# Reordering the tensor engine's cross-attention transposes, score matmuls and retention work inside the software-pipelined turn

A Trainium2 kernel in raw Bass, reviewed for correctness before it was run.

## The reference

~~~python
import numpy as np
import jax
import jax.numpy as jnp
def _softmax(x, axis=-1):
    return jax.nn.softmax(x, axis=axis)
def _gelu(x):
    return jax.nn.gelu(x, approximate=True)
def _silu(x):
    return jax.nn.silu(x)
def _sigmoid(x):
    return jax.nn.sigmoid(x)
def _layernorm(x, axis=-1, eps=1e-05):
    m = jnp.mean(x, axis=axis, keepdims=True)
    v = jnp.var(x, axis=axis, keepdims=True)
    return (x - m) / jnp.sqrt(v + eps)
def _scatter_add(tgt, idx, src, axis=0):
    return tgt.at[idx].add(src)
def _segment_sum(src, seg, n):
    return jax.ops.segment_sum(src, seg, n)
kernel_name = 'mk_decoder_preln_d1_seqx_r4_d2cd27'
def setup_inputs(seed: int=0):
    np.random.seed(seed)
    _w = jnp.asarray
    def _rec_inputs():
        import jax
        import jax.numpy as jnp
        _rk = jax.random.key(seed)
        x = 2.818e-05 + 1 * jax.random.normal(jax.random.fold_in(_rk, 1), (16, 256, 256), jnp.float32)
        _lenS = 256 - jax.random.randint(jax.random.fold_in(_rk, 7), (16,), 0, max(1, 256 // 4) + 1, jnp.int32)
        _lenS2 = 256 - jax.random.randint(jax.random.fold_in(_rk, 8), (16,), 0, max(1, 256 // 4) + 1, jnp.int32)
        _ctx_2048P = jax.random.normal(jax.random.fold_in(_rk, 11), (16, 16, 512), jnp.float32)
        _ctx_2048c = jax.random.dirichlet(jax.random.fold_in(_rk, 511), 0.3 * jnp.ones((16,), jnp.float32), (16, 256))
        _ctx_2048t = jnp.einsum('bsk,bkd->bsd', _ctx_2048c, _ctx_2048P)
        _ctx_2048t = _ctx_2048t * jax.lax.rsqrt(jnp.mean(jnp.square(_ctx_2048t)) + 1e-12) * 0.953939
        ctx_2048 = -0.000125008 + 0.999885 * (_ctx_2048t + 0.3 * jax.random.normal(jax.random.fold_in(_rk, 611), (16, 256, 512), jnp.float32))
        _validS = jnp.arange(256)[None, :] < _lenS[:, None]
        _validS2 = jnp.arange(256)[None, :] < _lenS2[:, None]
        _causal = jnp.tril(jnp.ones((256, 256), dtype=bool))
        mask_BxS2_fk1 = jnp.where(jnp.broadcast_to(_validS2[:, :], (16, 256)), 1.0, 0.0).astype(jnp.float32)
        return (x, ctx_2048, mask_BxS2_fk1)
    x, ctx_2048, mask_BxS2_fk1 = _rec_inputs()
    def _L0_attn_setup():
        import jax, jax.numpy as jnp
        import numpy as np
        B, T, HS = (2, 512, 256)
        QK, VD, NH = (256, 512, 8)
        HD_QK, HD_V = (QK // NH, VD // NH)
        SCALE_BASE = 512.0
        EPS = 1e-05
        def _xpos(q, k, offset=0):
            L, D = (q.shape[1], q.shape[-1])
            half = D // 2
            scale_vec = (jnp.arange(0, D, 2, dtype=jnp.float32) + 0.4 * D) / (1.4 * D)
            pos = jnp.arange(L + offset, dtype=jnp.float32)
            scale = scale_vec[None, :] ** (pos[:, None] / SCALE_BASE)
            inv_freq = 1.0 / 10000.0 ** (jnp.arange(half, dtype=jnp.float32) / half)
            sinus = pos[:, None] * inv_freq[None, :]
            sin, cos = (jnp.sin(sinus), jnp.cos(sinus))
            scale, sin, cos = (scale[-L:], sin[-L:], cos[-L:])
            def dup(m):
                return jnp.repeat(m, 2, axis=-1)
            def rot(x):
                x1, x2 = (x[..., ::2], x[..., 1::2])
                return jnp.stack((-x2, x1), axis=-1).reshape(x.shape)
            def apply(x, s):
                return x * dup(cos * s) + rot(x) * dup(sin * s)
            return (apply(q, scale), apply(k, 1.0 / scale))
        def _reference_tuple_inner(hidden_states, w_qkv, w_gated, w_proj, decay):
            Bsz, L, _ = hidden_states.shape
            qkv = hidden_states @ w_qkv.T
            q, k, v = (qkv[..., :QK], qkv[..., QK:2 * QK], qkv[..., 2 * QK:])
            q, k = _xpos(q, k)
            q = q.reshape(Bsz, L, NH, HD_QK).transpose(0, 2, 1, 3)
            k = k.reshape(Bsz, L, NH, HD_QK).transpose(0, 2, 1, 3)
            v = v.reshape(Bsz, L, NH, HD_V).transpose(0, 2, 1, 3)
            idx = jnp.arange(L)
            expo = idx[:, None] - idx[None, :]
            causal = expo >= 0
            dm = jnp.where(causal[None], decay[:, None, None] ** jnp.where(causal, expo, 0).astype(jnp.float32)[None], 0.0)
            scale = HD_QK ** (-0.5)
            retention = jnp.einsum('bhtd,bhsd->bhts', q, k) * scale * dm[None]
            out = jnp.einsum('bhts,bhsv->bhtv', retention, v)
            curr_kv = jnp.einsum('bhsd,bhsv,hs->bhdv', k, v, dm[:, -1, :])
            x = out.transpose(0, 2, 1, 3).reshape(Bsz, L, NH, HD_V)
            mu = x.mean(-1, keepdims=True)
            var = ((x - mu) ** 2).mean(-1, keepdims=True)
            normed = ((x - mu) / jnp.sqrt(var + EPS)).reshape(Bsz, L, VD)
            gate = jax.nn.silu(hidden_states @ w_gated.T)
            y = gate * normed @ w_proj.T
            return (y, curr_kv)
        key = jax.random.key(seed)
        ks = jax.random.split(key, 4)
        hidden_states = jax.random.normal(ks[0], (B, T, HS), dtype=jnp.float32)
        w_qkv = jax.random.normal(ks[1], (2 * QK + VD, HS), dtype=jnp.float32) * 0.02
        w_gated = jax.random.normal(ks[2], (VD, HS), dtype=jnp.float32) * 0.02
        w_proj = jax.random.normal(ks[3], (HS, VD), dtype=jnp.float32) * 0.02
        decay = jnp.asarray(1.0 - np.exp(np.linspace(np.log(1 / 32), np.log(1 / 128), NH)), dtype=jnp.float32)
        return {'hidden_states': hidden_states, 'w_qkv': w_qkv, 'w_gated': w_gated, 'w_proj': w_proj, 'decay': decay}
    _L0_attn_all = _L0_attn_setup()
    _L0_attn_in = {k: v for k, v in _L0_attn_all.items() if k in ('w_qkv', 'w_gated', 'w_proj', 'decay')}
    del _L0_attn_all
    def _L0_xattn_setup():
        import jax, jax.numpy as jnp
        import numpy as np
        B, S, T = (32, 128, 128)
        SRC_SIZE, TGT_SIZE, OUT_SIZE, NUM_HEAD = (512, 256, 256, 8)
        HEAD_DIM = OUT_SIZE // NUM_HEAD
        key = jax.random.key(seed)
        ks = jax.random.split(key, 12)
        src = jax.random.normal(ks[0], (B, S, SRC_SIZE), dtype=jnp.float32)
        tgt = jax.random.normal(ks[1], (B, T, TGT_SIZE), dtype=jnp.float32)
        src_mask = (jax.random.uniform(ks[2], (B, S)) > 0.3).astype(jnp.float32)
        src_mask = src_mask.at[:, 0].set(1.0)
        tgt_mask = (jax.random.uniform(ks[3], (B, T)) > 0.3).astype(jnp.float32)
        tgt_mask = tgt_mask.at[:, 0].set(1.0)
        def lin(k, out_f, in_f):
            return jax.random.normal(k, (out_f, in_f), dtype=jnp.float32) / np.sqrt(in_f)
        W_src = lin(ks[4], 2 * OUT_SIZE, SRC_SIZE)
        b_src = jnp.zeros((2 * OUT_SIZE,), jnp.float32)
        W_tgt = lin(ks[5], OUT_SIZE, TGT_SIZE)
        b_tgt = jnp.zeros((OUT_SIZE,), jnp.float32)
        W_out = lin(ks[6], OUT_SIZE, OUT_SIZE + TGT_SIZE)
        b_out = jnp.zeros((OUT_SIZE,), jnp.float32)
        return {'src': src, 'tgt': tgt, 'src_mask': src_mask, 'tgt_mask': tgt_mask, 'W_src': W_src, 'b_src': b_src, 'W_tgt': W_tgt, 'b_tgt': b_tgt, 'W_out': W_out, 'b_out': b_out}
    _L0_xattn_all = _L0_xattn_setup()
    _L0_xattn_in = {k: v for k, v in _L0_xattn_all.items() if k in ('W_src', 'b_src', 'W_tgt', 'b_tgt', 'W_out', 'b_out')}
    del _L0_xattn_all
    def _L0_ffn_setup():
        import jax, jax.numpy as jnp
        import numpy as np
        B, F, D, H, E, K = (4, 512, 256, 512, 8, 2)
        key = jax.random.key(seed)
        ks = jax.random.split(key, 9)
        sc = lambda k, shape, fan_in: jax.random.normal(k, shape, jnp.float32) * fan_in ** (-0.5)
        return {'x': jax.random.normal(ks[0], (B, F, D), jnp.float32), 'rw1': sc(ks[1], (D, D), D), 'rb1': jnp.zeros((D,), jnp.float32), 'rw2': sc(ks[2], (D, E), D), 'rb2': jnp.zeros((E,), jnp.float32), 'ew1': sc(ks[3], (E, D, H), D), 'eb1': jnp.zeros((E, H), jnp.float32), 'ew2': sc(ks[4], (E, H, D), H), 'eb2': jnp.zeros((E, D), jnp.float32)}
    _L0_ffn_all = _L0_ffn_setup()
    _L0_ffn_in = {k: v for k, v in _L0_ffn_all.items() if k in ('rw1', 'rb1', 'rw2', 'rb2', 'ew1', 'eb1', 'ew2', 'eb2')}
    del _L0_ffn_all
    return {'x': x, 'ctx_2048': ctx_2048, 'mask_BxS2_fk1': mask_BxS2_fk1, 'L0_attn_w_qkv': _L0_attn_in['w_qkv'], 'L0_attn_w_gated': _L0_attn_in['w_gated'], 'L0_attn_w_proj': _L0_attn_in['w_proj'], 'L0_attn_decay': _L0_attn_in['decay'], 'L0_xattn_W_src': _L0_xattn_in['W_src'], 'L0_xattn_b_src': _L0_xattn_in['b_src'], 'L0_xattn_W_tgt': _L0_xattn_in['W_tgt'], 'L0_xattn_b_tgt': _L0_xattn_in['b_tgt'], 'L0_xattn_W_out': _L0_xattn_in['W_out'], 'L0_xattn_b_out': _L0_xattn_in['b_out'], 'L0_ffn_rw1': _L0_ffn_in['rw1'], 'L0_ffn_rb1': _L0_ffn_in['rb1'], 'L0_ffn_rw2': _L0_ffn_in['rw2'], 'L0_ffn_rb2': _L0_ffn_in['rb2'], 'L0_ffn_ew1': _L0_ffn_in['ew1'], 'L0_ffn_eb1': _L0_ffn_in['eb1'], 'L0_ffn_ew2': _L0_ffn_in['ew2'], 'L0_ffn_eb2': _L0_ffn_in['eb2']}
def reference(x, ctx_2048, mask_BxS2_fk1, L0_attn_w_qkv, L0_attn_w_gated, L0_attn_w_proj, L0_attn_decay, L0_xattn_W_src, L0_xattn_b_src, L0_xattn_W_tgt, L0_xattn_b_tgt, L0_xattn_W_out, L0_xattn_b_out, L0_ffn_rw1, L0_ffn_rb1, L0_ffn_rw2, L0_ffn_rb2, L0_ffn_ew1, L0_ffn_eb1, L0_ffn_ew2, L0_ffn_eb2):
    import jax
    import jax.numpy as jnp
    def _L0_attn_ref(hidden_states, w_qkv, w_gated, w_proj, decay):
        import jax, jax.numpy as jnp
        import numpy as np
        B, T, HS = (2, 512, 256)
        QK, VD, NH = (256, 512, 8)
        HD_QK, HD_V = (QK // NH, VD // NH)
        SCALE_BASE = 512.0
        EPS = 1e-05
        def _xpos(q, k, offset=0):
            L, D = (q.shape[1], q.shape[-1])
            half = D // 2
            scale_vec = (jnp.arange(0, D, 2, dtype=jnp.float32) + 0.4 * D) / (1.4 * D)
            pos = jnp.arange(L + offset, dtype=jnp.float32)
            scale = scale_vec[None, :] ** (pos[:, None] / SCALE_BASE)
            inv_freq = 1.0 / 10000.0 ** (jnp.arange(half, dtype=jnp.float32) / half)
            sinus = pos[:, None] * inv_freq[None, :]
            sin, cos = (jnp.sin(sinus), jnp.cos(sinus))
            scale, sin, cos = (scale[-L:], sin[-L:], cos[-L:])
            def dup(m):
                return jnp.repeat(m, 2, axis=-1)
            def rot(x):
                x1, x2 = (x[..., ::2], x[..., 1::2])
                return jnp.stack((-x2, x1), axis=-1).reshape(x.shape)
            def apply(x, s):
                return x * dup(cos * s) + rot(x) * dup(sin * s)
            return (apply(q, scale), apply(k, 1.0 / scale))
        def _reference_tuple_inner(hidden_states, w_qkv, w_gated, w_proj, decay):
            Bsz, L, _ = hidden_states.shape
            qkv = hidden_states @ w_qkv.T
            q, k, v = (qkv[..., :QK], qkv[..., QK:2 * QK], qkv[..., 2 * QK:])
            q, k = _xpos(q, k)
            q = q.reshape(Bsz, L, NH, HD_QK).transpose(0, 2, 1, 3)
            k = k.reshape(Bsz, L, NH, HD_QK).transpose(0, 2, 1, 3)
            v = v.reshape(Bsz, L, NH, HD_V).transpose(0, 2, 1, 3)
            idx = jnp.arange(L)
            expo = idx[:, None] - idx[None, :]
            causal = expo >= 0
            dm = jnp.where(causal[None], decay[:, None, None] ** jnp.where(causal, expo, 0).astype(jnp.float32)[None], 0.0)
            scale = HD_QK ** (-0.5)
            retention = jnp.einsum('bhtd,bhsd->bhts', q, k) * scale * dm[None]
            out = jnp.einsum('bhts,bhsv->bhtv', retention, v)
            curr_kv = jnp.einsum('bhsd,bhsv,hs->bhdv', k, v, dm[:, -1, :])
            x = out.transpose(0, 2, 1, 3).reshape(Bsz, L, NH, HD_V)
            mu = x.mean(-1, keepdims=True)
            var = ((x - mu) ** 2).mean(-1, keepdims=True)
            normed = ((x - mu) / jnp.sqrt(var + EPS)).reshape(Bsz, L, VD)
            gate = jax.nn.silu(hidden_states @ w_gated.T)
            y = gate * normed @ w_proj.T
            return (y, curr_kv)
        return _reference_tuple_inner(hidden_states, w_qkv, w_gated, w_proj, decay)[0]
    def _L0_xattn_ref(src, tgt, src_mask, tgt_mask, W_src, b_src, W_tgt, b_tgt, W_out, b_out):
        import jax, jax.numpy as jnp
        import numpy as np
        B, S, T = (32, 128, 128)
        SRC_SIZE, TGT_SIZE, OUT_SIZE, NUM_HEAD = (512, 256, 256, 8)
        HEAD_DIM = OUT_SIZE // NUM_HEAD
        b, s, _ = src.shape
        t = tgt.shape[1]
        src_trans = jnp.einsum('bsf,of->bso', src, W_src) + b_src
        tgt_trans = jnp.einsum('btf,of->bto', tgt, W_tgt) + b_tgt
        src_trans = src_trans * src_mask[:, :, None]
        tgt_trans = tgt_trans * tgt_mask[:, :, None]
        src_key, src_val = jnp.split(src_trans, 2, axis=2)
        k = src_key.reshape(b, s, NUM_HEAD, HEAD_DIM)
        v = src_val.reshape(b, s, NUM_HEAD, HEAD_DIM)
        q = tgt_trans.reshape(b, t, NUM_HEAD, HEAD_DIM)
        scores = jnp.einsum('bthd,bshd->bhts', q, k) / np.sqrt(HEAD_DIM)
        scores = jnp.where(src_mask[:, None, None, :] == 0, -jnp.inf, scores)
        attn = jax.nn.softmax(scores, axis=-1)
        tgt_update = jnp.einsum('bhts,bshd->bthd', attn, v).reshape(b, t, OUT_SIZE)
        cat_tgt = jnp.concatenate([tgt, tgt_update], axis=2)
        return jnp.einsum('btf,of->bto', cat_tgt, W_out) + b_out
    def _L0_ffn_ref(x, rw1, rb1, rw2, rb2, ew1, eb1, ew2, eb2):
        import jax, jax.numpy as jnp
        import numpy as np
        B, F, D, H, E, K = (4, 512, 256, 512, 8, 2)
        b, f, d = x.shape
        t = x.reshape(b * f, d)
        logits = jax.nn.silu(t @ rw1 + rb1) @ rw2 + rb2
        vals, idx = jax.lax.top_k(logits, K)
        rows = jnp.arange(t.shape[0])[:, None]
        masked = jnp.full_like(logits, -jnp.inf).at[rows, idx].set(vals)
        w = jax.nn.softmax(masked, axis=1)
        eh = jax.nn.silu(jnp.einsum('td,edh->teh', t, ew1) + eb1[None])
        eo = jnp.einsum('teh,ehd->ted', eh, ew2) + eb2[None]
        y = t + jnp.einsum('te,ted->td', w, eo)
        return y.reshape(b, f, d)
    x = x + _L0_attn_ref(_layernorm(x, axis=-1), L0_attn_w_qkv, L0_attn_w_gated, L0_attn_w_proj, L0_attn_decay)
    x = x + _L0_xattn_ref(ctx_2048, _layernorm(x, axis=-1), mask_BxS2_fk1, mask_BxS2_fk1, L0_xattn_W_src, L0_xattn_b_src, L0_xattn_W_tgt, L0_xattn_b_tgt, L0_xattn_W_out, L0_xattn_b_out)
    x = x + _L0_ffn_ref(_layernorm(x, axis=-1), L0_ffn_rw1, L0_ffn_rb1, L0_ffn_rw2, L0_ffn_rb2, L0_ffn_ew1, L0_ffn_eb1, L0_ffn_ew2, L0_ffn_eb2)
    return x
_drawn_inputs = setup_inputs
def setup_inputs(seed=0):
    import zlib
    import numpy as np
    out = dict(_drawn_inputs(seed))
    spreads = {'L0_xattn_b_src': (0.0, 0.1),
     'L0_xattn_b_tgt': (0.0, 0.361),
     'L0_xattn_b_out': (0.0, 0.1),
     'L0_ffn_rb1': (0.0, 0.1),
     'L0_ffn_rb2': (0.0, 0.1),
     'L0_ffn_eb1': (0.0, 0.418),
     'L0_ffn_eb2': (0.0, 0.1)}
    factors = {}
    for name, (base, spread) in spreads.items():
        noise = np.random.default_rng([zlib.crc32(name.encode()), seed]).standard_normal(out[name].shape)
        drawn = base * np.exp(spread * noise) if base else spread * noise
        out[name] = jnp.asarray(drawn.astype(out[name].dtype))
    for name, factor in factors.items():
        out[name] = (out[name] * factor).astype(out[name].dtype)
    return out
~~~

## The kernel before

This version passed the check below.

Parts that the change does not touch are left out, as marked.

~~~python
import concourse.bass as bass
from concourse import mybir
from contextlib import ExitStack
B, T, D, CTX = 16, 256, 256, 512
P = 128
NT = B * T // P
TPB = T // P
KD, KC = D // P, CTX // P
NH = 8
DV = 512 // NH
DH = D // NH
HPG = P // DH
KV = 512 // P
E, H = 8, 512
KH = H // P
SC = T + P
EPS = 1e-5
BANK = 512
NEG = -1e30
R_ITEMS = (["dve"] * 4 + ["act"] * 2 + ["dve", "act"] + ["dve"] * 4 + ["act"] + ["dve"] * 4 + ["dve"] * 3 + ["act"]
           + [None] + ["dve"] * 2)
(R_XT, R_QK, R_G, R_QT, R_KT, R_V, R_S, R_O, R_VAR, R_GT, R_RB) = (
    0, 1, (3, 11), 4, 5, (7, 12), (6, 8, 9, 10, 13, 14, 15, 16), 17, 19, 20, 22)
X_ITEMS = (["dve"] * 3 + ["act"] * 5 + ["act", "dve"] * 2 + ["act"] * 4 + ["act", "dve"] * 2
# ... lines 25 to 27 left out
Z_ITEMS = ["act", "act", "dve", "dve"]
Z_T3, Z_R1, Z_LG, Z_RK = 0, 1, 2, 3
R_BANKS, X_BANKS, Z_BANKS = 3, 4, 1
TOPK = 2
CAP = B * T + P
FT = (TOPK * B * T + E * (P - 1)) // P
FT += -FT % 4
CONSTS = 17
EARLY = 4
ROWS = E * CAP + P
C_ID, C_W, C_E, ROW = D, D + 1, D + 3, D + 4
SCALE = DH ** -0.5
# ... lines 40 to 48 left out
def build(nc, x, ctxT, maskrow, maskcol, wqkT, wvT, wgT, wpT, decay, wsT, bsk, bsv, wtT, bt, woT, bo,
# ... lines 50 to 53 left out
    ALU = mybir.AluOpType
    ACT = mybir.ActivationFunctionType
    AX = mybir.AxisListType
    slot_in = nc.dram_tensor("slot_in", (ROWS, ROW), f32, kind="Internal").ap()
    ctx = ExitStack()
    with ctx:
        def sb(name, shape, dt=f32, stack=None):
            return (stack or ctx).enter_context(nc.sbuf_tensor(name, shape, dt))
        def sem(name):
            return ctx.enter_context(nc.semaphore(name))
        psum = ctx.enter_context(nc.psum_tensor("psum", [P, 8, BANK], f32))
# ... lines 65 to 98 left out
        DM = s1("DM", [P, NH, SC])
        rot_a = s1("rot_a", [P, TPB, 2 * D])
        vc = s1("vc", [P, TPB, 512])
        R = s1("R", [P, NH, SC])
# ... lines 103 to 344 left out
        C_QK, C_G, C_V, C_S, C_T, C_O = 1, 2, 3, 4, 5, 6
# ... lines 346 to 443 left out
        def _(pe):
            def mm(o, l, r, first, last):
                return nc.tensor.matmul(o, l, r, start=first, stop=last)
            PAIRS = ((0, 0), (0, 1), (1, 0))
# ... lines 448 to 471 left out
                    filled("r", last)
            def r_v(b, t, half):
                if half == 0:
                    pe.wait_ge(*r_free(b, R_V[t]))
                for n, (a, w) in enumerate(PAIRS):
                    last = mm(rbank(R_V[t]), xnT[:, a, half, t * P:(t + 1) * P], w_vc[:, w, half, :],
                              half == 0 and n == 0, half == KD - 1 and n == 2)
                if half == KD - 1:
                    filled("r", last)
            def r_g(b, n, half):
                if half == 0:
                    pe.wait_ge(*r_free(b, R_G[n]))
                g = 2 * n + half
                last = product(rbank(R_G[n])[:, half * T:(half + 1) * T], KD,
                               lambda k, a: w_g[:, a, k, g * P:(g + 1) * P], lambda k, a: xnT[:, a, k, :])
                if half == 1:
                    filled("r", last)
            def r_qkt(b):
                pe.wait_ge(rot, TPB * (b + 1))
                for n in range(2):
                    pe.wait_ge(*r_free(b, R_QT + n))
                    filled("r", transpose_rows(rbank(R_QT + n), rot_a[:, :, n * D:(n + 1) * D], KD))
            def r_scores(b, h):
                if h == 0:
                    pe.wait_ge(*r_read(b, R_KT))
                pe.wait_ge(*r_free(b, R_S[h]))
                g, r = h // HPG, DH * (h % HPG)
                o = rbank(R_S[h])
                mm(o[:, 0:T], kT[r:r + DH, g, 0:P], qT[r:r + DH, g, :], True, True)
                filled("r", mm(o[:, T:SC], kT[r:r + DH, g, P:T], qT[r:r + DH, g, P:T], True, True))
            def r_out(b):
                pe.wait_ge(*r_read(b, R_S[-1]))
                pe.wait_ge(*r_read(b, R_V[1]))
                for n in range(2):
                    pe.wait_ge(*r_free(b, R_O + n))
                    for j in range(2):
                        for half in range(2):
                            h = 2 * (2 * n + j) + half
                            o = rbank(R_O + n)[DV * half:DV * (half + 1), j * T:(j + 1) * T]
                            mm(o, vc[:, 0, h * DV:(h + 1) * DV], R[:, h, 0:T], True, False)
                            last = mm(o[:, P:T], vc[:, 1, h * DV:(h + 1) * DV], R[:, h, T:SC], False, True)
                    filled("r", last)
            def r_var(b):
                pe.wait_ge(sq_done, 2 * (b + 1))
                pe.wait_ge(*r_free(b, R_VAR))
                for t in range(TPB):
                    for g in range(KV):
                        last = mm(rbank(R_VAR)[:, t * NH:(t + 1) * NH], sq[:, g, t * P:(t + 1) * P], sel64[:, g, :],
                                  g == 0, g == KV - 1)
                filled("r", last)
            def r_gt(b):
                pe.wait_ge(gr_s, 2 * (b + 1))
                pe.wait_ge(*r_free(b, R_GT))
                for t in range(TPB):
                    last = nc.tensor.transpose(rbank(R_GT)[0:2 * NH, t * P:(t + 1) * P],
                                               gr_parts[:, t].rearrange("p a h -> p (a h)").bitcast(f32), ident[:])
                filled("r", last)
            def r_rb(b):
                pe.wait_ge(*r_read(b, R_GT))
                for n in range(2):
                    pe.wait_ge(*r_free(b, R_RB + n))
                    for j in range(2):
                        last = mm(rbank(R_RB + n)[:, j * T:(j + 1) * T], sel8[:, 2 * n + j, :], gr[:], True, True)
                    filled("r", last)
            def x_y(b):
                pe.wait_ge(*r_read(b, R_RB + 1))
                pe.wait_ge(*x_free(b, X_Y))
                for t in range(TPB):
                    for g in range(KV):
                        last = mm(xbank(X_Y)[:, t * D:(t + 1) * D], gate[:, g, t * P:(t + 1) * P], w_p[:, g, :],
                                  g == 0, g == KV - 1)
                filled("x", last)
            def x_t2(b):
                pe.wait_ge(xn_s[1], TPB * (b + 1))
                pe.wait_ge(*x_free(b, X_T2))
                filled("x", transpose_rows(xbank(X_T2), xn2, KD))
            def x_k(b):
                pe.wait_ge(ctx_lo, b + 1)
                pe.wait_ge(*x_free(b - 1, X_NK))
                for g in range(KD):
                    last = product(xbank(X_NK)[:, g * T:(g + 1) * T], KC,
                                   lambda k, a: w_s[:, a, k, g * P:(g + 1) * P], lambda k, a: ctx_sb[:, a, k, :])
                filled("x", last)
            def x_v(b, t):
                pe.wait_ge(*(x_free(b, X_V1) if t else x_free(b - 1, X_NV)))
                o = xbank(X_V1 if t else X_NV)[:, 0:D]
                product(o, KC, lambda k, a: ctx_sb[:, a, k, t * P:(t + 1) * P], lambda k, a: w_s[:, a, k, D:2 * D],
                        ends=False)
                filled("x", mm(o, ones2[:], b_vo[:, 0:D], False, True))
            def x_q(b):
                pe.wait_ge(*x_read(b, X_T2))
                pe.wait_ge(*x_free(b, X_Q))
                for g in range(KD):
                    last = product(xbank(X_Q)[:, g * T:(g + 1) * T], KD,
                                   lambda k, a: w_t[:, a, k, g * P:(g + 1) * P], lambda k, a: t2T[:, a, k, :])
                filled("x", last)
            def x_scores(b, t, r):
                if t == 0 and r == 0:
                    pe.wait_ge(*x_read(b, X_Q))
                    pe.wait_ge(neg_done, b + 1)
                n = X_S[t][r]
                pe.wait_ge(*x_free(b, n))
                o = xbank(n)
                for g in range(KD):
                    mm(o[:, g * T:(g + 1) * T], q2T[DH * r:DH * (r + 1), g, t * P:(t + 1) * P],
                       k2T[DH * r:DH * (r + 1), g, :], True, False)
                    last = mm(o[:, g * T:(g + 1) * T], ones1b[DH * r:DH * r + 1, :], neg[DH * r:DH * r + 1, :],
                              False, True)
                filled("x", last)
            def x_probs(b, t, r):
                n = X_P[t] + r
                pe.wait_ge(*x_read(b, X_S[t][r]))
                pe.wait_ge(*x_free(b, n))
                for s in range(TPB):
                    for g in range(KD):
                        last = nc.tensor.transpose(xbank(n)[:, (s * KD + g) * P:(s * KD + g + 1) * P],
                                                   pr[:, g * HPG + r, s * P:(s + 1) * P], ident[:])
                filled("x", last)
            def x_u(b):
                pe.wait_ge(ri_s, 2 * (b + 1))
                pe.wait_ge(*x_free(b, X_RS))
                for t in range(TPB):
                    last = nc.tensor.transpose(xbank(X_RS)[0:2 * NH, t * P:(t + 1) * P],
                                               ri_parts[:, t].rearrange("p a h -> p (a h)").bitcast(f32), ident[:])
                filled("x", last)
                pe.wait_ge(*x_read(b, X_P[1] + 2))
                pe.wait_ge(*x_read(b, X_P[1] + 3))
                pe.wait_ge(*x_free(b, X_U))
                for h in range(NH):
                    g, r = h // HPG, DH * (h % HPG)
                    for s in range(TPB):
                        last = mm(xbank(X_U)[r:r + DH, g * T:(g + 1) * T], v2[:, s, h * DH:(h + 1) * DH],
                                  pT[:, s, h, :], s == 0, s == TPB - 1)
                filled("x", last)
            def x_rb(b):
                pe.wait_ge(*x_read(b, X_RS))
                pe.wait_ge(*x_free(b, X_RB))
                for g in range(KD):
                    last = mm(xbank(X_RB)[:, g * T:(g + 1) * T], selh[:, g, :], riT[:], True, True)
                filled("x", last)
            def x_out(b, t):
                if t == 0:
                    pe.wait_ge(uT_lo, b + 1)
                    pe.wait_ge(*x_free(b, X_O))
                o = xbank(X_O)[:, t * D:(t + 1) * D]
                product(o, 2 * KD, lambda k, a: (t2T if k < KD else uT)[:, a, k % KD, t * P:(t + 1) * P],
                        lambda k, a: w_o[:, a, k, :], ends=False)
                last = mm(o, ones2[:], b_vo[:, D:2 * D], False, True)
                if t == TPB - 1:
                    filled("x", last)
            def z_t3(b):
                pe.wait_ge(xn_s[2], TPB * (b + 1))
                pe.wait_ge(*z_free(b, Z_T3))
                filled("z", transpose_rows(zbank, xn3, KD))
            def z_r1(b, g):
                if g == 0:
                    pe.wait_ge(*z_read(b, Z_T3))
                    pe.wait_ge(*z_free(b, Z_R1))
                for k in range(KD):
                    last = mm(zbank[:, g * T:(g + 1) * T], w_r1[:, k, g * P:(g + 1) * P], t3T[:, k, :],
                              k == 0, k == KD - 1)
                if g == KD - 1:
                    filled("z", last)
            def z_lg(b):
                pe.wait_ge(r1_s, b + 1)
                pe.wait_ge(*z_free(b, Z_LG))
                for t in range(TPB):
                    for k in range(KD):
                        last = mm(zbank[:, t * E:(t + 1) * E], r1[:, k, t * P:(t + 1) * P], w_r2[:, k, :],
                                  k == 0, k == KD - 1)
                filled("z", last)
            def z_rank(b):
                pe.wait_ge(pick_s, b + 1)
                pe.wait_ge(*z_free(b, Z_RK))
                o = zbank
                mm(o[:, 0:E], before[:], pick[:, 0, :], True, True)
                mm(o[:, E:2 * E], before[:], pick[:, 1, :], True, False)
                mm(o[:, E:2 * E], onesb[:], pick[:, 0, :], False, True)
                mm(o[:, 2 * E:3 * E], onesb[:], pick[:, 0, :], True, False)
                filled("z", mm(o[:, 2 * E:3 * E], onesb[:], pick[:, 1, :], False, True))
            def turn(i, r, x, z):
                j, k = i - 1, i - 2
                if r: r_xt(i)
                if x: x_v(j, 0)
                if x: x_y(j)
                if z: z_t3(k)
                if r: r_qk(i)
                if z: z_r1(k, 0)
                if x: x_t2(j)
                if z: z_r1(k, 1)
                if r: r_g(i, 0, 0)
                if r: r_g(i, 0, 1)
                if x: x_q(j)
                if z: z_lg(k)
                if x: x_v(j, 1)
                if x: x_scores(j, 0, 0)
                if x: x_scores(j, 0, 1)
                if r: r_qkt(i)
                if x: x_scores(j, 0, 2)
                if r: r_v(i, 0, 0)
                if x: x_scores(j, 0, 3)
                if r: r_scores(i, 0)
                if x: x_probs(j, 0, 0)
                if r: r_v(i, 0, 1)
                if r: r_scores(i, 1)
                if x: x_probs(j, 0, 1)
                if r: r_scores(i, 2)
                if x: x_probs(j, 0, 2)
                if z: z_rank(k)
                if r: r_scores(i, 3)
                if x: x_probs(j, 0, 3)
                if x: x_scores(j, 1, 0)
                if r: r_g(i, 1, 0)
                if x: x_scores(j, 1, 1)
                if r: r_g(i, 1, 1)
                if x: x_scores(j, 1, 2)
                if r: r_v(i, 1, 0)
                if x: x_scores(j, 1, 3)
                if r: r_v(i, 1, 1)
                for h in range(4):
                    if r: r_scores(i, 4 + h)
                    if x: x_probs(j, 1, h)
                if r: r_out(i)
                if x: x_u(j)
                if r: r_var(i)
                if x: x_rb(j)
                if r: x_k(i)
                elif x: pe.drain().then_inc(x_filled, 1)
                if x: x_out(j, 0)
                if r: r_gt(i)
                if x: x_out(j, 1)
                if r: r_rb(i)
            pe.wait_ge(ld["ident"], 16)
            pe.sem_inc(x_filled, X_NK)
            r_xt(0)
            pe.wait_ge(const_lo, C_QK)
            r_qk(0)
            pe.wait_ge(const_lo, C_G)
            r_g(0, 0, 0)
            r_g(0, 0, 1)
            r_qkt(0)
            pe.wait_ge(const_lo, C_V)
            r_v(0, 0, 0)
            r_scores(0, 0)
            r_v(0, 0, 1)
            for h in range(1, 4):
                r_scores(0, h)
            r_g(0, 1, 0)
            r_g(0, 1, 1)
            r_v(0, 1, 0)
            r_v(0, 1, 1)
            for h in range(4, NH):
                r_scores(0, h)
            r_out(0)
            pe.wait_ge(ld["const"], CONSTS * 16)
            r_var(0)
            r_gt(0)
            pe.wait_ge(const_lo, C_S)
            x_k(0)
            pe.drain().then_inc(x_filled, 1)
            pe.wait_ge(bvo_in, 4 * 16)
            pe.wait_ge(sel_s, 2)
            r_rb(0)
            pe.wait_ge(ld["wp"], 16)
            pe.wait_ge(ld["r"], 16)
            pe.wait_ge(const_lo, C_O)
            turn(1, True, True, False)
            with pe.Fori(2, B - 1) as i:
                turn(i, True, True, True)
            turn(B - 1, True, True, True)
            turn(B, False, True, True)
            turn(B + 1, False, False, True)
            pe.drain().then_inc(phase1, 1)
            def turn_rows(i, half, slot):
                pe.wait_ge(xt_in[slot], 16 * (half + 1))
                pe.wait_ge(xT_lo, done(i - 2))
                for k in range(KD):
                    last = nc.tensor.transpose(psum[:, slot, k * P:(k + 1) * P], xt[:, slot, k * P:(k + 1) * P],
                                               ident[:])
                last.then_inc(xT_f, 1)
            def hidden(i, e, slot):
                pe.wait_ge(xT_lo, done(i))
                pe.wait_ge(sil_s, done(i - 2))
                o = psum[:, 2 + slot, :]
                for k in range(KD):
                    for n, (a, w) in enumerate(PAIRS):
                        mm(o, xT[:, slot, a, k * P:(k + 1) * P],
                           w12[:, bass.ds(e, 1), 0, w, k * H:(k + 1) * H].rearrange("p a f -> p (a f)"),
                           k == 0 and n == 0, False)
                mm(o, ones2[:], bias[:, bass.ds(e * H, H)], False, True).then_inc(l1_f, 1)
            def turn_hidden(i, slot):
                pe.wait_ge(sil_s, done(i))
                pe.wait_ge(hT_lo, done(i - 2))
                for k in range(KH):
                    last = nc.tensor.transpose(psum[:, 4 + slot, k * P:(k + 1) * P], hid[:, slot, k * P:(k + 1) * P],
                                               ident[:])
                last.then_inc(hT_f, 1)
            def output(i, e, slot):
                pe.wait_ge(hT_lo, done(i))
                pe.wait_ge(y_s, done(i - 2))
                o = psum[:, 6 + slot, 0:D]
                for k in range(KH):
                    for n, (a, w) in enumerate(PAIRS):
                        mm(o, hT[:, slot, a, k * P:(k + 1) * P],
                           w12[:, bass.ds(e, 1), 1, w, k * D:(k + 1) * D].rearrange("p a f -> p (a f)"),
                           k == 0 and n == 0, False)
                mm(o, ones2[:], bias[:, bass.ds(e * D + E * H, D)], False, True).then_inc(l2_f, 1)
            experts = {}
            def expert(i):
                return pe.value_load(tab[0:1, 0, bass.ds(i, 1)], min_val=0, max_val=E - 1)
            def step(i, half, k, rows=True, out=True, turned=True):
                slot = k % 2
                experts[k] = expert(i)
                e_out = experts[k - 2] if k > 1 else expert(i - 2) if out else None
                if rows:
                    turn_rows(i + 1, half + slot, 1 - slot)
                hidden(i, experts[k], slot)
                if turned:
                    turn_hidden(i - 1, 1 - slot)
                if out:
                    output(i - 2, e_out, slot)
            pe.sem_inc(xT_f, 2)
            pe.sem_inc(l1_f, 2)
            pe.sem_inc(hT_f, 2)
            pe.sem_inc(l2_f, 2)
            pe.wait_ge(tab_s, 4)
            pe.wait_ge(bias_in, 4 * 16)
            turn_rows(0, 0, 0)
            pe.wait_ge(lo_w, 2 * E)
            step(0, 0, 0, out=False, turned=False)
            step(1, 0, 1, out=False)
            step(2, 1, 2)
            step(3, 1, 3)
            with pe.Fori(1, FT // 4 - 1) as turn:
                for k in range(4):
                    step(4 * turn + k, 2 * turn + k // 2, k)
            for k in range(3):
                step(FT - 4 + k, FT // 2 - 2 + k // 2, k)
            step(FT - 1, FT // 2 - 1, 3, rows=False)
            turn_hidden(FT - 1, 1)
            output(FT - 2, expert(FT - 2), 0)
            output(FT - 1, expert(FT - 1), 1)
        @block.vector
        def _(dve):
            V = nc.vector
            def norm_stats(b, n, rows):
                hold(dve)
                for t in range(TPB):
                    V.bn_stats(stats[:, n, t, :], rows[:, t, :]).then_inc(stat[n], 1)
                dve.wait_ge(stat[n], TPB * (b + 1))
                hold(dve)
                for t in range(TPB):
                    V.bn_aggr(mv[:, n, t, :], stats[:, n, t, :]).then_inc(aggr[n], 1)
            def norm_rows(b, n, rows, dst):
                dve.wait_ge(rstd_s[n], b + 1)
                for t in range(TPB):
                    V.tensor_scalar(dst[:, t, :], rows[:, t, :], mv[:, n, t, 0:1], rstd[:, n, t:t + 1],
                                    ALU.subtract, ALU.mult).then_inc(xn_s[n], 1)
            def r_norm1a(b):
                dve.wait_ge(xa_in, 16 * (b + 1))
                norm_stats(b, 0, xa)
            def r_norm1b(b):
                if not isinstance(b, int) or b > 0:
                    dve.wait_ge(r_filled, r_item(b - 1, R_XT))
                norm_rows(b, 0, xa, xn)
            def r_low(b):
                dve.wait_ge(xnT_hi, b + 1)
                V.tensor_tensor(xnT[:, 1].rearrange("p c s -> p (c s)"), rbank(R_XT),
                                xnT[:, 0].rearrange("p c s -> p (c s)").bitcast(f32), ALU.subtract
                                ).then_inc(r_by_dve, 1)
            def r_rotate(b, tiles_):
                for t in tiles_:
                    dve.wait_ge(r_filled, r_item(b, R_QK + t))
                    p = rbank(R_QK + t)
                    V.tensor_tensor(rot_a[:, t, :], p, rc[:, t, :], ALU.mult).then_inc(rotab, 1)
                    pv = p.rearrange("p (h two j) -> p h two j", two=2, j=DH // 2)
                    sv = rs[:, t, :].rearrange("p (h two j) -> p h two j", two=2, j=DH // 2)
                    bv = rot_b[:, t, :].rearrange("p (h two j) -> p h two j", two=2, j=DH // 2)
                    V.tensor_tensor(bv[:, :, 0, :], pv[:, :, 1, :], sv[:, :, 0, :], ALU.mult).then_inc(rotab, 1)
                    V.tensor_tensor(bv[:, :, 1, :], pv[:, :, 0, :], sv[:, :, 1, :], ALU.mult
                                    ).then_inc(r_by_dve, 1)
            def r_gate(b, n):
                dve.wait_ge(th_g, 2 * b + n + 1)
                V.scalar_tensor_tensor(gate[:, 2 * n:2 * n + 2, :].rearrange("p a s -> p (a s)"),
                                       gate[:, 2 * n:2 * n + 2, :].rearrange("p a s -> p (a s)"), 1.0,
                                       rbank(R_G[n]), ALU.add, ALU.mult).then_inc(r_by_dve, 1)
            def r_decay(b, heads):
                for h in heads:
                    dve.wait_ge(r_filled, r_item(b, R_S[h]))
                    V.tensor_tensor(R[:, h, :], rbank(R_S[h])[:, 0:SC], DM[:, h, :], ALU.mult
                                    ).then_inc(r_by_dve, 1)
            def r_z(b):
                for n in range(2):
                    dve.wait_ge(sq_done, 2 * b + n + 1)
                    V.tensor_tensor(gate[:, 2 * n:2 * n + 2, :].rearrange("p a s -> p (a s)"), rbank(R_O + n),
                                    gate[:, 2 * n:2 * n + 2, :].rearrange("p a s -> p (a s)"), ALU.mult
                                    ).then_inc(r_by_dve, 1)
            def r_var(b):
                dve.wait_ge(r_filled, r_item(b, R_VAR))
                V.tensor_scalar(gvt[:].rearrange("p t h -> p (t h)"), rbank(R_VAR)[:, 0:TPB * NH], EPS, 4.0,
                                ALU.add, ALU.mult).then_inc(r_by_dve, 1)
            def r_y(b):
                dve.wait_ge(*r_read(b, R_O + 1))
# ... lines 875 to 902 left out
            def x_max(b, t, rs):
                for r in rs:
# ... lines 905 to 909 left out
                    V.tensor_scalar(nmx[:, t, r::HPG], mx[:, t, r::HPG], -SCALE, None, ALU.mult
                                    ).then_inc(nmx_s, 1)
            def x_probs(b, t, r):
                n = X_P[t] + r
                dve.wait_ge(x_filled, x_item(b, n))
# ... lines 915 to 1006 left out
            def turn(i, r, x, z):
# ... lines 1008 to 1023 left out
                if z: z_pick(k)
                if x: x_probs(j, 0, 1)
                if r: r_decay(i, (2, 3))
                if x: x_probs(j, 0, 3)
                if more: r_norm1a(i + 1)
                if x: x_max(j, 1, (0, 1))
# ... lines 1030 to 1033 left out
                if r: r_decay(i, (4, 5))
                if x: x_probs(j, 1, 1)
                if r: r_decay(i, (6, 7))
                if x: x_rinv(j)
                if x: x_probs(j, 1, 3)
                if r: r_z(i)
                if r: r_var(i)
# ... lines 1041 to 1223 left out
        def _(act):
            A = nc.scalar
# ... lines 1226 to 1266 left out
            def x_exp(b, t, r):
# ... lines 1268 to 1275 left out
                ins.then_inc(x_by_act, 1)
            def x_probs(b, t, r):
                n = X_P[t] + r
                act.wait_ge(x_filled, x_item(b, n))
# ... lines 1280 to 1305 left out
            def turn(i, r, x, z):
# ... lines 1307 to 1321 left out
                if z: z_route(k)
                if x: x_probs(j, 0, 0)
                if x: x_probs(j, 0, 2)
                if r: high_context(i)
                if r: r_g(i, 1)
# ... lines 1327 to 1330 left out
                if x: x_exp(j, 1, 3)
                if x: x_probs(j, 1, 0)
                if x: x_probs(j, 1, 2)
                if r: r_sq(i)
                if x: x_u(j)
# ... lines 1336 to 1427 left out
        def _(pool):
            G = nc.gpsimd
# ... lines 1430 to 1518 left out
def shape_constants():
# ... lines 1520 to 1542 left out
    iota = np.tile(np.arange(E, dtype=f), (P, 1))
    return {"rot_c": rot_c, "rot_s": rot_s, "delta": delta, "ident_in": np.eye(P, dtype=f),
            "sel64_in": sel64, "sel8_in": np.concatenate([sel8, sel8]), "selh_in": np.concatenate([selh, selh]), "iota_in": iota,
            "iota_t_in": np.tile(np.arange(FT, dtype=f), (P, 1)),
            "before_in": np.triu(np.ones((P, P), f), 1),
            "pad_in": np.where(np.arange(ROW)[None, :] == C_ID, B * T + np.arange(P)[:, None], 0).astype(f),
            "parity_in": np.tile(np.arange(FT) % 2, (P, 1)).astype(f),
            "ids_in": np.arange(B * T, dtype=f).reshape(NT, P).T,
            "base_in": np.tile(np.arange(E, dtype=f) * f(CAP), (P, 1))}
def kernel(**inputs):
# ... lines 1553 to 1582 left out
    for name, v in arrays.items():
        v = np.ascontiguousarray(v)
        feed["in_" + name] = v
        args[name] = nc.dram_tensor("in_" + name, v.shape, mb.dt.from_np(v.dtype), kind="ExternalInput").ap()
    args["out"] = nc.dram_tensor("out", (B * T + P, D), mb.dt.float32, kind="ExternalOutput").ap()
# ... lines 1588 to 1591 left out
~~~

## The change

The tensor engine's turn interleaves retention for batch `i`, cross-attention for batch `i-1` and routing for batch `i-2`. The change issues the first probability transposes, `x_probs(j, 0, 0)`, two steps earlier, ahead of the last score group of row tile 0 and the first retention scores. Those transposes depend only on the exponentials of score group (0, 0). The arithmetic, banks and operands stay as they were.

~~~diff
--- before.py
+++ after.py
@@ -668,11 +668,11 @@
                 if x: x_scores(j, 0, 1)
                 if r: r_qkt(i)
                 if x: x_scores(j, 0, 2)
                 if r: r_v(i, 0, 0)
+                if x: x_probs(j, 0, 0)
                 if x: x_scores(j, 0, 3)
                 if r: r_scores(i, 0)
-                if x: x_probs(j, 0, 0)
                 if r: r_v(i, 0, 1)
                 if r: r_scores(i, 1)
                 if x: x_probs(j, 0, 1)
                 if r: r_scores(i, 2)
~~~

## The check

The check is the build for the chip, then a run in the instruction-level simulator with its race detector on. The run must end, and the outputs must be finite and agree with the reference within bounds. The ways it can end:

A. it passes
B. a data race: two accesses to the same memory (SBUF, PSUM or DRAM) that nothing orders, a PSUM bank conflict among them
C. a semaphore race: a wait that different increments can meet, or an increment or clear that is not ordered with a wait and can change what the wait sees
D. deadlock or hang: instructions wait on each other for ever, whether the build finds the cycle, the simulator stops, or the run times out
E. NaN or inf turns up in an output or on the way
F. wrong values: finite, but they differ from the reference by more than the check allows
G. a read of memory that was never written or still holds another tile's data, or an access out of bounds
H. the build refuses the kernel: no space, an operand or instruction that the hardware rules do not allow, or a check of the builder such as low-precision accumulation
I. the chip stops the program with an error

## The review, before the run

**The X ring and `x_filled` (highest risk).** The cross-attention PSUM work runs through a ring of `X_BANKS = 4` banks. Each item has a fixed index, and the tensor engine marks completion with `filled("x", last)`. One counter, `x_filled`, serves every item. A reader waits for the count of its own index, as in `act.wait_ge(x_filled, x_item(b, n))`. The count identifies an item only if the tensor engine fills items in index order.

The visible part of `X_ITEMS` is `["dve"] * 3 + ["act"] * 5 + ["act", "dve"] * 2 + ...`. It fits the old order: Y, T2, Q; then V1 and four score groups; then four probability groups alternating act and dve. Both engines' `x_probs` calls agree with that alternation. So S(0,3) is index 7 and P(0,0) is index 8. `n = X_P[t] + r` requires the P indices to be contiguous, so P(0,0) cannot have taken index 7 with P(0,1) at 9. The diff changes no table.

Let c be the `x_filled` value once S(0,2) is full.
- Before: S(0,3) makes it c+1 and P(0,0) makes it c+2.
- After: P(0,0) makes it c+1 and S(0,3) makes it c+2.
- The readers of S(0,3) still wait for c+1, and the reader of P(0,0) still waits for c+2.

The P(0,0) reader is late but safe. The S(0,3) reader is not. `x_max` on the Vector engine takes the row maximum of S(0,3), and its wait is now met by the transposes of P(0,0). Those went to bank 8 % 4 = 0, while S(0,3) lives in bank 7 % 4 = 3. The tensor engine starts the S(0,3) matmuls right after those transposes, so Vector reads bank 3 while it is being written, or while it still holds V1. Nothing else visible orders that read after the write. `x_exp(j, 0, 3)` follows the same premature count through the maximum. The old order is never restored, so this occurs in every turn with `x` true, first in `turn(1, True, True, False)`.

**Bank reuse.** P(0,0) writes the bank of S(0,0) after `pe.wait_ge(*x_read(b, X_S[t][r]))` and `x_free`. S(0,3) waits for the Scalar engine's release of V1, index 3. The release counters are kept by the readers, whose order is unchanged. These are safe.

**Totals per turn.** The number of `x_filled` increments is unchanged. From P(0,1) onward every index matches its count again, so no drift accumulates across the `Fori`.

**Deadlock.** The tensor engine now blocks on the exponential of S(0,0) before it issues S(0,3) and `r_scores(i, 0)`. That closes a cycle only if Vector must process S(0,3) or `r_decay` of head 0 before it delivers the maxima for S(0,0). `x_max` takes a group of `r` values, and the visible call uses `(0, 1)`. With pairs in row tile 0 as well, the maximum of S(0,0) needs only S(0,0), issued earlier. The calls for row tile 0 are not shown, so a small chance remains.

**The R ring.** `r_v(i, 0, 0)`, `r_scores(i, 0)` and `r_v(i, 0, 1)` keep their relative order, so `r_filled` still matches indices 6 and 7. The half-finished V accumulation sits in its own R bank, and `x_probs` writes only the X banks. This is safe.

**`pr` and `pT`.** P(0,0) reads `pr` heads `g * HPG + 0`, written by the exponentials of S(0,0), for which it waits. Its reader still waits for a later count. This is safe.

**Shapes, dtypes, build rules.** No instruction changes its operands, and matmul flags within each bank are intact. If the race were ignored, the maximum would come from old or mixed contents, finite and possibly harmless after softmax normalisation. The race detector should stop the run before the values matter.

**Least trusted place.** The `x_filled` count that stands for S(0,3), now produced by P(0,0).

Chances: A 2%, B 84%, C 2%, D 8%, E 1%, F 2%, G 1%, H 0%, I 0%.

Forecast: B

## The result

The version failed with a data race.

~~~text
PsumBankConflict: PSUM bank conflict (core 0): DVE READ(psum) and the earlier PE WRITE(psum) both use PSUM bank 6, partitions 0-31, and nothing orders them: the earlier instruction is PE instruction #239 and engine DVE is only synchronized with PE instructions through #235. Two engines may not access one 2048-byte PSUM bank within the same 32-partition quadrant at the same time, reads included and whether or not their bytes overlap (here partitions 0-127 on PE and 0-127 on DVE): the bank is one single-ported RAM per partition and the hardware does not arbitrate. On trn2 the NEFF runs to completion and NRT reports TRAINIUM_NC_ERROR_TYPE_PSUM_COLLISION (NRT_EXEC_COMPLETED_WITH_ERR, code 1004), a colliding read can return corrupted data and a colliding Activation or DVE write is mostly dropped; measured for every pairing of a PE write, an Activation read or write and a DVE read or write in one block, clean across quadrants and across banks. Order the two with a semaphore wait, or put them on different banks. (neuron-cc's scheduler fences such pairs, in a pass concourse does not run; Tile serializes the accesses to each PSUM bank.)
Prior Instruction I-720 :  PE Matmult out=[dt.float32@psum_set+3328:[[4096, 128], [1, 256]]] in=[dt.bfloat16@neg_set+24576:[[256, 1], [1, 256]], dt.bfloat16@ones1b_set+12288:[[128, 1], [1, 128]]] start_tensor_calc=False stop_tensor_calc=True tile_size=(32, 128) tile_position=(96, 0)  update:S[x_filled]++1
Current Instruction I-3978 : DVE TensorReduce wait:S[x_filled]>=34 out=[dt.float32@mx_set+3:[[16, 128], [4, 2]]] in=[dt.float32@psum_set+3072:[[4096, 128], [256, 2], [1, 256]]] op=AluOpType.max axis=AxisListType.X  update:S[mx_s]++1
~~~

## The repair

A later version passed the same check. Against the failing version:

~~~diff
--- before.py
+++ after.py
@@ -663,20 +663,20 @@
                 if r: r_g(i, 0, 1)
                 if x: x_q(j)
                 if z: z_lg(k)
                 if x: x_v(j, 1)
                 if x: x_scores(j, 0, 0)
                 if x: x_scores(j, 0, 1)
                 if r: r_qkt(i)
                 if x: x_scores(j, 0, 2)
                 if r: r_v(i, 0, 0)
+                if x: x_scores(j, 0, 3)
                 if x: x_probs(j, 0, 0)
-                if x: x_scores(j, 0, 3)
                 if r: r_scores(i, 0)
                 if r: r_v(i, 0, 1)
                 if r: r_scores(i, 1)
                 if x: x_probs(j, 0, 1)
                 if r: r_scores(i, 2)
                 if x: x_probs(j, 0, 2)
                 if z: z_rank(k)
                 if r: r_scores(i, 3)
                 if x: x_probs(j, 0, 3)
~~~

## Why

**Fault.** All cross-attention PSUM items report through one semaphore, `x_filled`. A reader names its item only by a count, as in `dve.wait_ge(x_filled, x_item(b, n))`. That works only while the tensor engine fills items in index order. The failing version moves `x_probs(j, 0, 0)` above `x_scores(j, 0, 3)`, although score group (0, 3) still holds the earlier index. No index table and no reader changed.

**The count in `turn(1, True, True, False)`, with `j` = 0.** Taking indices in the old fill order:
- Y, T2, Q and V1 are 0 to 3, and the score groups of row tile 0 are 4 to 7.
- The probability groups of tile 0 are 8 to 11, the scores of tile 1 are 12 to 15, and its probabilities are 16 to 19.
- RS, U and RB are 20 to 22, so `X_NK` is 23.

The line defining `X_NK` is left out, so 23 is inferred.

`pe.sem_inc(x_filled, X_NK)` gives 23, `x_k(0)` 24, and `pe.drain().then_inc(x_filled, 1)` 25. In the turn, `x_v(0, 0)` gives 26, Y 27, T2 28, Q 29, V1 30, and S(0,0) to S(0,2) give 31 to 33. In the old order S(0,3) gives 34. In the failing order P(0,0) gives 34 and S(0,3) gives 35.

**The message.** The reader is a max reduction with `wait:S[x_filled]>=34`. It writes `mx_set+3` with step 4, which is `r` = 3, `t` = 0. Its source `psum_set+3072` is 6 × 512, bank 6. Retention has three banks and cross-attention four, so index 7, slot 7 % 4 = 3, is physical bank 3 + 3 = 6.

The writer sits at `tile_position=(96, 0)`, which is `DH * 3`. It writes the second half of the same bank from `neg` and `ones1b`, so it is the last matmul of `x_scores(0, 0, 3)`. That call issues four matmuls. This fits a vector engine synchronized through #235, the end of P(0,0), against a write at #239. The wait of 34 is met by the transposes, and nothing orders the read after the score matmuls.

**Repair.** It puts `x_scores(j, 0, 3)` back ahead of `x_probs(j, 0, 0)`. S(0,3) makes 34 again and P(0,0) makes 35. The existing wait then orders the read after its own matmuls, which is a cure and not a silenced check.

P(0,0) stays ahead of `r_scores(i, 0)`, one place earlier than in the version that first passed. That part has nothing to do with the fault: `r_scores` counts on `r_filled` and uses other banks, and the repaired run passed with it.

**Not settled.** The values a run would have produced without the detector are not shown. Nothing is shown of later turns of the failing version. The same swap stands in every turn with `x` true.

## On a chip

Likely harmful: the P(0,0) transposes release the vector engine just as the tensor engine starts writing that bank, and the Trainium skill's PSUM page reports measured collisions between a TensorE write and a VectorE read, with error 1004 and mostly wrong data for the reader. If the read came wholly before the writes, the maximum would be taken from contents older than the finished scores; if the vector engine were late enough to read after them, the maximum would be right, but nothing ensures that. That follows from the code and was not run on a chip.

## The review in hindsight

The review was right, and the deciding step was to number the fills: "The readers of S(0,3) still wait for c+1", while the transposes of P(0,0) now make c+1. It named the reader, the writer and the first turn, and the tool's wait of 34 is that c+1.

One imprecision: it gave S(0,3) "bank 7 % 4 = 3" and then said that the vector engine reads "bank 3". That is the slot within the cross-attention ring. `R_BANKS, X_BANKS, Z_BANKS = 3, 4, 1` puts it at physical bank 6, as the message says.

The 8% it kept for a deadlock closes, for this point in turn 1, with the tool output. PE instruction #239 follows the P(0,0) transposes in program order, so the tensor engine got past its wait on the exponential of S(0,0).

## What to carry to other kernels

Where one counting semaphore serves many buffers in turn, the order of the producer's increments is part of the protocol. Before moving a producing step, check whether it passes another step that increments the same semaphore. If it does, leave the order alone, or renumber the items and recheck every wait, bank and release count that follows from an index. Moving a step past work that counts on a different semaphore and uses different banks does not disturb this numbering, as the repaired version shows.
